# A change to a kernel

A Trainium2 kernel in raw Bass. Each change is traced through the code before it is run; then its result is given, and at the end why.

## The inputs

The reference program's inputs, by name, type and shape:

~~~text
L0_attn_a_hidden_states: float32 [4, 256, 512]
L0_attn_a_w_attn: float32 [512, 1536]
L0_attn_a_b_attn: float32 [1536]
L0_attn_a_w_proj: float32 [512, 512]
L0_attn_a_b_proj: float32 [512]
L0_attn_b_w_gate: float32 [1376, 512]
L0_attn_b_w_up: float32 [1376, 512]
L0_attn_b_w_down: float32 [512, 1376]
L0_ffn_gate_w: float32 [513, 3]
L0_ffn_gate_b: float32 [3]
L0_ffn_w1: float32 [3, 512, 512]
L0_ffn_b1: float32 [3, 512]
L0_ffn_w2: float32 [3, 512, 512]
L0_ffn_b2: float32 [3, 512]
~~~

## The kernel

This version passes the check below. Parts that the changes do not touch are left out, as marked.

~~~python
from contextlib import ExitStack
from typing import NamedTuple
import numpy as np
import concourse.bass as bass
from concourse import mybir
F32 = mybir.dt.float32
F32R = mybir.dt.float32r
BF16 = mybir.dt.bfloat16
U16 = mybir.dt.uint16
I32 = mybir.dt.int32
ALU = mybir.AluOpType
ACT = mybir.ActivationFunctionType
# ... lines 13 to 29 left out
def need(eng, signal, step, k):
    if signal.count(step, k) > 0:
        eng.wait_ge(signal.sem, signal.count(step, k))
# ... lines 33 to 72 left out
class MLPSignals(NamedTuple):
# ... lines 74 to 84 left out
    mask: Signal
# ... lines 86 to 94 left out
def bf16_parts(a, n):
    out = []
    for _ in range(n):
        top = (a.astype(np.float32).view(np.uint32) & 0xFFFF0000).view(np.float32)
        out.append((top.view(np.uint32) >> 16).astype(np.uint16))
        a = a - top.astype(np.float64)
# ... lines 101 to 114 left out
def build(nc, x_in, w_attn, b_attn, w_proj, b_proj, w_gate, w_up, w_down,
          gate_w, gate_b, w1_in, b1_in, w2_in, b2_in, k_alibi, q_alibi, out):
    B, S, D = x_in.shape
# ... lines 118 to 120 left out
    T = B * S // P
    TB = S // P
    E = w1_in.shape[0]
    I = w_gate.shape[1]
# ... lines 125 to 140 left out
    with ExitStack() as ctx:
# ... lines 142 to 147 left out
        def sb(name, shape, dt, offset=None):
# ... lines 149 to 151 left out
            if offset is None:
# ... lines 153 to 214 left out
        W = 4 * KC * D * E
        LATE = 2 * W
        FFN_AT = LATE + W
        FFN_SIZE = 41344
        G_AT = FFN_AT + FFN_SIZE
        H_AT = G_AT + W
# ... lines 221 to 264 left out
        w2_first = split_weight("w2_first", W, LATE)
        w1_second = split_weight("w1_second", G_AT, H_AT)
# ... lines 267 to 328 left out
        ps = ctx.enter_context(nc.psum_tensor("ps", [P, 8, 512], F32))
# ... lines 330 to 376 left out
        group = GroupSignals(scaled=sig("route_scaled", 2), sums=sig("route_sums", 1), taken=sig("route_taken", 1),
# ... lines 378 to 380 left out
        route1 = Route(*rows1, [group, group.later(1)])
        route2 = Route(*rows1.later(T), [group.later(2), group.later(3)])
# ... lines 383 to 389 left out
        mlp = MLPSignals(row=sig("mlp_row", 1), hT_ps=sig("mlp_hT_ps", 1), hT=sig("mlp_hT", 2),
                         hT_low=sig("mlp_hT_low", 1), gate=sig("mlp_gate", 1), up=sig("mlp_up", 2),
                         silu=sig("mlp_silu", 1), size=sig("mlp_size", 1), probe=sig("mlp_probe", 2 + 3 * len(STEPS)),
                         pick=sig("mlp_pick", 7), check=sig("mlp_check", 1), mask=sig("mlp_mask", 2), prod=sig("mlp_prod", 2),
# ... lines 394 to 397 left out
        w1_high, w1_low, w2_high, w2_low = (sig(n, E) for n in ("w1_high", "w1_low", "w2_high", "w2_low"))
# ... lines 399 to 412 left out
        HT_BANK, Y_BANK, AT_BANK = 6, 7, (4, 5)
        FIRST_HT_BANKS = (5, 4)
        FIRST_W2 = (2, 0, 1)
        PROD_BANK = (6, 4, 3)
        CHECK_BANK = 7
        gate_ps = ps[:, 0:3, :].rearrange("p b n -> p (b n)")[:, 0:I]
        up_ps = ps[:, 3:6, :].rearrange("p b n -> p (b n)")[:, 0:I]
        check_ps = ps[0:1, CHECK_BANK, 0:1]
# ... lines 421 to 441 left out
        def _(sp):
# ... lines 443 to 513 left out
            load_experts(w2_in, w2_first[0], w2_here, FIRST_W2)
# ... lines 515 to 523 left out
            load_experts(w1_in, w1_second[0], w1_here, range(E))
# ... lines 525 to 533 left out
        def _(pool):
# ... lines 535 to 591 left out
            def scale_route(norm, route, k):
                first, last = GROUPS[k]
                ts = slice(first * TB, last * TB)
                need(pool, norm.rstd, last * TB - 1, 3)
                need(pool, route.mag, last * TB - 1, 1)
                nc.gpsimd.tensor_tensor(abs_n[:, ts], abs_sum[:, ts], ln_rstd[:, ts],
                                        ALU.mult).then_inc(route.groups[k].scaled.sem, 1)
                need(pool, route.logit, last * TB - 1, E)
                nc.gpsimd.tensor_tensor(logits_n[:, ts, :], logits[:, ts, :],
                                        ln_rstd[:, ts].unsqueeze(2).broadcast_to([P, (last - first) * TB, E]),
                                        ALU.mult).then_inc(route.groups[k].scaled.sem, 1)
            def weight_low(weight, w_high, w_low, use, e):
                need(pool, w_high, use, e + 1)
                raw, low, high = weight
                for c in range(KC):
                    last = nc.gpsimd.tensor_tensor(low[:, e, c], raw[:, e, c], high[:, e, c].bitcast(F32),
                                                   ALU.subtract)
                last.then_inc(w_low.sem, 1)
# ... lines 610 to 621 left out
            scale_route(norm2, route1, 0)
            for t in range((B - 2) * TB, T):
                norm_rstd(norm2, t)
            scale_route(norm2, route1, 1)
# ... lines 626 to 636 left out
            for n in range(T):
# ... lines 638 to 641 left out
                if n == T - 3:
                    scale_route(norm4, route2, 0)
                elif n == T - 2:
                    weight_low(w1_second, w1_high, w1_low, 1, 0)
            norm_rstd(norm4, T - 1)
            scale_route(norm4, route2, 1)
        @block.scalar
        def _(act):
# ... lines 650 to 686 left out
                    nc.scalar.activation(abs_junk[:, :], gate_v[:, 0:D, e], ACT.Copy,
                                         accum_out=gate_sum[:, e:e + 1]).then_inc(gate_ok, 1)
                    act.wait_ge(gate_ok, e + 1)
                nc.scalar.mul(gate_mean[:, :], gate_sum[:, :], -1.0 / D).then_inc(gate_ok, 1)
                act.wait_ge(gate_ok, E + 1)
                for e in range(E):
                    nc.scalar.activation(gate_v[:, 0:D, e], gate_v[:, 0:D, e], ACT.Identity,
                                         bias=gate_mean[:, e:e + 1]).then_inc(gate_ok, 1)
            def second_weights(w2, use, es=range(E)):
                for e in es:
                    weight_high(w2, w2_here, w2_high, use, e)
            def attend(b):
                for g in range(NG):
                    need(act, sT_ps, b, g + 1)
                    if g >= 2:
# ... lines 702 to 711 stand in the diff
                    for n in range(2):
                        normal_row(norm2, n, ffn1.row)
                    for n in range(2):
                        ffn_turned(ffn1, n, FIRST_HT_BANKS[n])
                if b >= 1:
                    magnitudes(norm2, route1, (b - 1) * TB + 1)
            def magnitudes(norm, route, t):
                need(act, norm.stat, t, 2)
                need(act, route.mag, t - 1, 1)
                nc.scalar.activation(abs_junk[:, :], x_sb[:, t, :], ACT.Abs, scale=-1.0, bias=ln_moments[:, t, 0:1],
                                     accum_out=abs_sum[:, t:t + 1]).then_inc(route.mag.sem, 1)
            def normal_row(norm, n, done):
                need(act, norm.rstd, n, 3)
                nc.scalar.activation(h_cur[:, n % 2, :], x_sb[:, n, :], ACT.Identity, scale=ln_rstd[:, n:n + 1],
                                     bias=ln_shift[:, n:n + 1]).then_inc(done.sem, 1)
# ... lines 727 to 787 left out
            for e in range(E):
                weight_high(w1_first, w1_here, w1_high, 0, e)
# ... lines 790 to 792 left out
            def ffn_act(ffn, norm, route, ending):
                for n in range(1, T + 2):
# ... lines 795 to 799 left out
                    if n < T and (n > 1 or ffn is ffn2):
# ... lines 801 to 813 left out
            def to_mlp(n):
# ... lines 815 to 817 left out
                        normal_row(norm3, row, mlp.row)
                    act.wait_ge(wg_here, 32)
                    for c in range(KC):
                        nc.scalar.copy(wg_hi[:, c], wg_raw[:, c]).then_inc(wg_high, 1)
                elif n == T + 1:
                    need(act, ffn1.mix, T - 1, 5)
                    need(act, ffn1.pre, T - 1, 2)
                    for c in range(KC):
                        nc.scalar.copy(wg_end_hi[c][:, :], wg_end_raw[:, c, :]).then_inc(wg_end_high, 1)
                    for row in range(3):
                        mlp_row(row)
            def mlp_row(n):
                need(act, mlp.hT_ps, n, 1)
                high, low, whole = turned(n)
                row_ps = ps[:, row_bank(n), :].rearrange("p (c t) -> p c t", c=KC)
                nc.scalar.copy(high, row_ps).then_inc(mlp.hT.sem, 1)
# ... lines 834 to 839 stand in the diff
            second_weights(w2_first, 0, FIRST_W2[1:])
            ffn_act(ffn1, norm2, route1, to_mlp)
            def sizes(n):
                rows, size = size_rows(n)
                if n == 0:
                    act.wait_ge(first_gate, 1)
                    nc.scalar.activation(rows[:, 0:IM], gate_ps[:, 0:IM], ACT.Silu).then_inc(first_silu, 1)
                need(act, mlp.gate, n, 1)
                need(act, mlp.prod, n - 2, 2)
                part = slice(IM if n == 0 else 0, I)
                nc.scalar.activation(rows[:, part], gate_ps[:, part], ACT.Silu).then_inc(mlp.silu.sem, 1)
                if n == 0:
                    act.wait_ge(first_silu, 1)
                need(act, mlp.silu, n, 1)
                nc.scalar.activation(size[:, :], rows[:, :], ACT.Abs,
# ... lines 855 to 873 left out
            for n in range(T):
# ... lines 875 to 882 left out
                if n >= 2:
                    magnitudes(norm4, route2, n - 2)
            route_exp(route2.groups[0], *GROUPS[0])
            for e in range(E):
                if e == E - 1:
                    need(act, mlp.prod, T - 2, 2)
                weight_high(w1_second, w1_here, w1_high, 1, e)
# ... lines 890 to 897 left out
            second_weights(w2_second, 1, range(E - 1))
            act.wait_ge(wd_read, 1)
            second_weights(w2_second, 1, (E - 1,))
            ffn_act(ffn2, norm4, route2, lambda n: None)
        @block.vector
        def _(dve):
# ... lines 904 to 943 left out
            def residue(b, f):
# ... lines 945 to 949 left out
                for i in range(2):
                    last = nc.vector.scalar_tensor_tensor(
# ... lines 952 to 976 left out
            def attend(b):
                def normalise(g):
                    need(dve, oTr_ps, b, g + 1)
                    o = work[g % 2][:, S:2 * S].rearrange("p (j h e) -> p j h e", j=TB, h=G)
                    nc.vector.reciprocal(rden[:, g % 2, :].rearrange("p (j h) -> p j h", j=TB),
                                         o[:, :, :, HD]).then_inc(rden_ok.sem, 1)
                    need(dve, rden_ok, b, g + 1)
                    scale = rden[:, g % 2, :].rearrange("p (j h) -> p j h", j=TB).unsqueeze(3)
                    nc.vector.tensor_tensor(
                        o_tok[:, :, g * G * HD:(g + 1) * G * HD].rearrange("p j (h d) -> p j h d", h=G),
                        o[:, :, :, 0:HD], scale.broadcast_to([P, TB, G, HD]), ALU.mult).then_inc(norm_ok.sem, 1)
                for g in range(NG):
                    need(dve, pv_ps, b, g + 1)
                    nc.vector.tensor_copy(outT[:, g % 2, :], work[g % 2][:, 0:S]).then_inc(outT_ok.sem, 1)
                    if g >= 1:
                        normalise(g - 1)
                    if b >= 1 and g < 2:
                        norm_stats(norm2, (b - 1) * TB + g)
# ... lines 995 to 1007 stand in the diff
                            i = (2, 4, 6, 7).index(g)
                            logit_row(route1, (b - 1) * TB + i // E, i % E)
                    elif b >= 2 and g >= 2:
                        logit_row(route1, (b - 1) * TB + (g - 2) // E, (g - 2) % E)
                    if b + 2 < B and g == 3:
                        if b == 0:
                            dve.wait_ge(x_rest, 16)
                        ln_moments_of(b + 2)
                    elif b + 2 < B and g == 5:
                        ln_rows(b + 2)
                normalise(NG - 1)
                if b == 1:
                    for e in (1, 2):
                        logit_row(route1, (b - 1) * TB + 1, e)
            def x_plus(b, j):
# ... lines 1023 to 1030 left out
            def logit_row(route, t, e):
                need(dve, route.logit, t, e)
                if t == 0 and e == 0:
                    dve.wait_ge(gate_ok, 2 * E + 1)
                nc.vector.scalar_tensor_tensor(out=junk[:, :], in0=x_sb[:, t, :], scalar=1.0,
                                               in1=gate_v[:, 0:D, e], op0=ALU.mult, op1=ALU.mult,
                                               accum_out=logits[:, t, e:e + 1]).then_inc(route.logit.sem, 1)
            def logit_rows(route, t):
                for e in range(E):
                    logit_row(route, t, e)
# ... lines 1041 to 1080 left out
            def steady(b, g):
                if g == 0:
                    value(b, 0)
                elif g == 1:
# ... lines 1085 to 1087 left out
                elif g == 2:
                    turned_heads_low(b - 1, 1)
                    value(b, 1)
                elif g == 3:
                    for j in range(TB):
                        turned_rows_low(b + 1, j)
                elif g == 5:
                    residue(b + 1, 0)
                elif g == 6:
# ... lines 1097 to 1106 left out
            class Router:
                def __init__(self, route, k, bank, column):
                    self.route, self.group = route, route.groups[k]
                    self.first, self.last = GROUPS[k]
                    self.nb = self.last - self.first
                    self.t0, self.t1 = self.first * TB, self.last * TB
                    self.nt = self.t1 - self.t0
                    self.sums = ps[:, bank, column:column + (2 + E) * self.nb]
                def post(self, ins):
                    links[0] += 1
                    ins.then_inc(route_chain, 1)
                def link(self, ins):
                    self.post(ins)
                    dve.wait_ge(route_chain, links[0])
                def row(self, i, n):
                    return tiny[:, i, 0:n]
                def tiles(self, i):
                    return self.row(i, self.nt * E).rearrange("p (b j e) -> p b j e", b=self.nb, j=TB)
                def take_sums(self):
                    need(dve, self.group.sums, 0, 1)
                    nc.vector.tensor_copy(self.row(1, (2 + E) * self.nb), self.sums).then_inc(self.group.taken.sem, 1)
                def scores(self):
                    nb, nt, row, link, post = self.nb, self.nt, self.row, self.link, self.post
                    tt, ts = nc.vector.tensor_tensor, nc.vector.tensor_scalar
                    need(dve, self.group.taken, 0, 1)
                    vis, text_ = row(1, nb), row(1, 2 * nb)[:, nb:2 * nb]
                    ahead = row(1, (2 + E) * nb)[:, 2 * nb:].rearrange("p (b e) -> p b e", b=nb)
                    link(ts(row(2, nb), vis, 1.0 / (VISION * D), 1e-8, ALU.mult, ALU.add))
                    link(nc.vector.reciprocal(row(3, nb), row(2, nb)))
                    link(nc.vector.scalar_tensor_tensor(out=row(4, nb), in0=text_, scalar=1.0 / ((S - VISION) * D),
                                                        in1=row(3, nb), op0=ALU.mult, op1=ALU.mult))
                    rg = row(5, nb * E).rearrange("p (b e) -> p b e", b=nb)
                    link(tt(rg, row(4, nb).unsqueeze(2).broadcast_to([P, nb, E]),
                            gate_v[:, D:D + 1, :].broadcast_to([P, nb, E]), ALU.mult))
                    link(tt(rg, rg, gate_bias[:, :].unsqueeze(1).broadcast_to([P, nb, E]), ALU.add))
                    self.token = row(6, nb * E).rearrange("p (b e) -> p b e", b=nb)
                    post(tt(self.token, ahead, rg, ALU.add))
                    need(dve, self.group.scaled, 0, 2)
                    link(tt(self.tiles(7), logits_n[:, self.t0:self.t1, :].rearrange("p (b j) e -> p b j e", b=nb),
                            rg.unsqueeze(2).broadcast_to([P, nb, TB, E]), ALU.add))
                    lg = row(7, nt * E).rearrange("p (t e) -> p t e", t=nt)
                    link(nc.vector.tensor_reduce(row(8, nt), lg, AX.X, ALU.max))
                    tt(row(0, nt * E).rearrange("p (t e) -> p t e", t=nt), lg,
                       row(8, nt).unsqueeze(2).broadcast_to([P, nt, E]),
                       ALU.subtract).then_inc(self.group.shifted.sem, 1)
                def ranks(self):
                    nb, row, link, post = self.nb, self.row, self.link, self.post
                    tt, ts = nc.vector.tensor_tensor, nc.vector.tensor_scalar
                    token = self.token
                    first_beats = row(11, 2 * nb).rearrange("p (b e) -> p b e", b=nb)
                    second_beats = row(12, nb)
                    post(tt(first_beats, token[:, :, 0:1].broadcast_to([P, nb, 2]), token[:, :, 1:3], ALU.is_ge))
                    link(tt(second_beats, token[:, :, 1], token[:, :, 2], ALU.is_ge))
                    rank = row(13, nb * E).rearrange("p (b e) -> p b e", b=nb)
                    post(nc.vector.scalar_tensor_tensor(out=rank[:, :, 0], in0=first_beats[:, :, 0], scalar=-1.0,
                                                        in1=first_beats[:, :, 1], op0=ALU.mult, op1=ALU.subtract))
                    post(tt(rank[:, :, 1], first_beats[:, :, 0], second_beats, ALU.subtract))
                    link(tt(rank[:, :, 2], first_beats[:, :, 1], second_beats, ALU.add))
                    self.has = row(14, 3 * nb * E).rearrange("p (s b e) -> p s b e", s=3, b=nb)
                    link(tt(self.has, rank.unsqueeze(1).broadcast_to([P, 3, nb, E]),
                            rank_of[:, :, :].unsqueeze(2).broadcast_to([P, 3, nb, E]), ALU.is_equal))
                    link(nc.vector.tensor_copy(experts[:, 0, self.first:self.last], self.has[:, 2, :, 0]))
# ... lines 1169 to 1177 stand in the diff
                    top = row(15, 2 * nt).rearrange("p (s t) -> p s t", s=2)
                    post(nc.vector.tensor_reduce(total, ex, AX.X, ALU.add))
                    post(nc.vector.tensor_reduce(least, ex, AX.X, ALU.min))
                    link(nc.vector.tensor_reduce(top[:, 0, :], ex, AX.X, ALU.max))
                    link(tt(two, total, least, ALU.subtract))
                    post(tt(top[:, 1, :], two, top[:, 0, :], ALU.subtract))
                    link(nc.vector.scalar_tensor_tensor(out=part, in0=total, scalar=1e-8, in1=two,
# ... lines 1185 to 1190 stand in the diff
                            (post if j < TB - 1 else link)(
                                tt(shares[s][:, :, j, :], top[:, s, j::TB].unsqueeze(2).broadcast_to([P, nb, E]),
                                   self.has[:, s, :, :], ALU.mult))
                def middle_weights(self):
                    nb, t0, t1, link, post = self.nb, self.t0, self.t1, self.link, self.post
                    tt, ts = nc.vector.tensor_tensor, nc.vector.tensor_scalar
                    shares = [coef[:, t0:t1, :].rearrange("p (b j) e -> p b j e", b=nb), self.tiles(16)]
                    link(tt(shares[0], shares[0], shares[1], ALU.add))
                    for s, out_expert in ((0, 0), (1, 2)):
                        post(tt(coef_mid[:, s, t0:t1].rearrange("p (b j) -> p b j", b=nb), shares[0][:, :, :, 1],
                                self.has[:, 2, :, out_expert].unsqueeze(2).broadcast_to([P, nb, TB]), ALU.mult))
                    dve.wait_ge(route_chain, links[0])
                    ts(coef_half[:, t0:t1], coef[:, t0:t1, 2], 0.5, None, ALU.mult).then_inc(self.group.coef.sem, 1)
            def low_part(dst, high, bank, signal):
                nc.vector.tensor_tensor(dst, ps[:, bank, :].rearrange("p (c t) -> p c t", c=KC),
                                        high.bitcast(F32), ALU.subtract).then_inc(signal.sem, 1)
            def weight_low(weight, w_high, w_low, use, e, place):
                need(dve, w_high, use, place + 1)
                raw, low, high = weight
                nc.vector.tensor_tensor(low[:, e], raw[:, e], high[:, e].bitcast(F32),
                                        ALU.subtract).then_inc(w_low.sem, 1)
# ... lines 1212 to 1214 left out
            router = Router(route1, 0, 7, 0)
            def last(g):
                if g == 0:
                    value(B - 1, 0)
                elif g == 1:
                    turned_heads_low(B - 2, 0)
                elif g == 2:
                    turned_heads_low(B - 2, 1)
                    value(B - 1, 1)
                elif g == 6:
                    router.take_sums()
            maxima(B - 1, last)
            for e in range(E):
                weight_low(w1_first, w1_high, w1_low, 0, e, e)
# ... lines 1229 to 1235 left out
            for e in range(2, 2 + E):
                logit_row(route1, (B - 2) * TB + e // E, e % E)
# ... lines 1238 to 1256 left out
            def second_bias(ffn, route, n):
                x = x_sb[:, n, :]
                if n == 0:
                    dve.wait_ge(b2_here, 16 if ffn is ffn1 else 32)
# ... lines 1261 to 1271 left out
            def finish(ffn, route, n, after):
# ... lines 1273 to 1282 left out
                if after is not None:
                    norm_stats(after, n)
            def ffn_dve(ffn, route, after, weights, rest, ending):
                router = Router(route, 1, HT_BANK, 0)
                for n in range(1, T + 2):
# ... lines 1288 to 1291 left out
                    if n < T and (n > 1 or ffn is ffn2):
# ... lines 1293 to 1295 left out
                    if n == 1:
                        weights()
                    if n == 2:
                        rest()
                        logit_rows(route, T - 2)
# ... lines 1301 to 1306 left out
                    if n == 2:
                        logit_rows(route, T - 1)
                    elif n == 3:
                        router.take_sums()
                        router.scores()
                        router.ranks()
                    elif n == 4:
                        router.weights()
                        router.middle_weights()
                    if n < T:
                        mix(ffn, route, n, 0)
            def second_weights(w2, use):
                for e in range(E):
                    weight_low(w2, w2_high, w2_low, use, e, e)
# ... lines 1321 to 1330 left out
            def first_w2_low(place):
                weight_low(w2_first, w2_high, w2_low, 0, FIRST_W2[place], place)
            first_w2_low(0)
            mix(ffn1, route1, 0, 0)
# ... lines 1335 to 1339 left out
            ffn_dve(ffn1, route1, norm3, lambda: first_w2_low(2), lambda: logit_row(route1, (B - 2) * TB + 1, 2),
                    gate_low)
            def search(n):
                k = [0]
                def link(ins):
                    ins.then_inc(mlp.pick.sem, 1)
                    k[0] += 1
                    need(dve, mlp.pick, n, k[0])
                rows, size = size_rows(n)
                need(dve, mlp.probe, n, mlp.probe.per)
                link(nc.vector.tensor_scalar(ladder[:, 0:1], minus_guess[:, n % 2:n % 2 + 1], -1.0, None, ALU.mult))
                link(nc.vector.tensor_scalar(short[:, :], probe_sum[:, n % 2:n % 2 + 1], -0.5, KEEP - I / 2,
                                             ALU.mult, ALU.add))
                need(dve, mlp.prodT_ps, n - 1, 3)
                link(nc.vector.scalar_tensor_tensor(out=mlp_prod[:, :], in0=size[:, :], scalar=ladder[:, 0:1],
                                                    in1=size[:, :], op0=ALU.is_lt, op1=ALU.mult))
                link(nc.vector.max(ladder[:, 1:1 + LADDER], mlp_prod[:, :]))
                link(nc.vector.scalar_tensor_tensor(out=pickout[:, :], in0=numbers[:, :], scalar=short[:, :],
                                                    in1=ladder[:, :], op0=ALU.is_equal, op1=ALU.mult,
                                                    accum_out=threshold[:, :]))
# ... lines 1360 to 1371 stand in the diff
                    search_bits(n)
                with dve.Else():
                    dve.sem_inc(mlp.slow.sem, SLOW)
                need(dve, mlp.slow, n, SLOW)
                nc.vector.tensor_tensor(rows[:, :], rows[:, :], mlp_flag[:, :], ALU.mult).then_inc(mlp.mask.sem, 1)
            def product(n):
                need(dve, mlp.mask, n, 2)
                need(dve, mlp.prodT_ps, n - 1, 3)
                for k, part in enumerate((slice(0, IM), slice(IM, I))):
                    need(dve, mlp.up, n, k + 1)
                    nc.vector.tensor_tensor(mlp_prod[:, part], size_rows(n)[0][:, part], up_ps[:, part], ALU.mult
                                            ).then_inc(mlp.prod.sem, 1)
            def search_bits(n):
                size = size_rows(n)[1]
                need(dve, mlp.pick, n, 7)
# ... lines 1387 to 1404 left out
                def link(ins):
# ... lines 1406 to 1411 left out
                link(nc.vector.tensor_scalar(mlp_flag[:, :], size[:, :], cut, None,
                                             ALU.is_ge, ALU.add, accum_out=cut_count[:, :]))
                link(nc.vector.tensor_scalar(surplus[:, :], cut_count[:, :], -float(KEEP), None, ALU.add))
                link(nc.vector.tensor_scalar(mlp_flag[:, :], size[:, :], cut, None, ALU.is_equal))
                link(nc.vector.tensor_tensor_scan(mlp_prod[:, :], mlp_flag[:, :], mlp_flag[:, :], 0.0,
                                                  ALU.add, ALU.bypass))
                link(nc.vector.scalar_tensor_tensor(out=mlp_flag[:, :], in0=mlp_prod[:, :], scalar=surplus[:, :],
                                                    in1=mlp_flag[:, :], op0=ALU.is_le, op1=ALU.mult))
                link(nc.vector.scalar_tensor_tensor(out=mlp_flag[:, :], in0=size[:, :], scalar=cut,
# ... lines 1421 to 1455 left out
                nc.vector.tensor_tensor(wu_lo[:, c], wu_raw[:, c], wu_hi[:, c].bitcast(F32),
                                        ALU.subtract).then_inc(wu_low, 1)
            nc.vector.tensor_copy(wu_end_hi[:, :, :], wu_end_raw[:, :, :]).then_inc(wu_high, 1)
            dve.wait_ge(wu_high, KC + 1)
            nc.vector.tensor_tensor(wu_end_lo[:, :, :], wu_end_raw[:, :, :], wu_end_hi[:, :, :].bitcast(F32),
                                    ALU.subtract).then_inc(wu_low, 1)
            dve.wait_ge(wd_here, 32)
            nc.vector.tensor_copy(wd_hi[:, :, :], wdT[:, SPLIT, :]).then_inc(wd_high, 1)
            dve.wait_ge(wd_high, 1)
            nc.vector.tensor_tensor(wd_lo[:, :, :], wdT[:, SPLIT, :], wd_hi[:, :, :].bitcast(F32),
                                    ALU.subtract).then_inc(wd_low, 1)
            router = Router(route2, 0, CHECK_BANK, 8)
            search(0)
            for n in range(T):
                if 1 <= n < T - 1:
# ... lines 1471 to 1494 stand in the diff
            ffn_dve(ffn2, route2, None, lambda: None, lambda: None, lambda n: None)
        @block.tensor
        def _(pe):
            def turn_rows(b):
                need(pe, h_ok, b, TB)
                for j in range(TB):
                    if b >= 1:
                        need(pe, v_out, b - 1, j + 1)
                    if b >= 2 and j == 0:
                        need(pe, oT_low, b - 2, TB)
                    for c in range(KC):
                        m = nc.tensor.transpose(row_banks(b)[j][:, c * P:(c + 1) * P],
                                                h_sb[:, j, c * P:(c + 1) * P], ident[:, :])
                    m.then_inc(hT_ps.sem, 1)
            projections = [(hT_ok, wqkv_high, rowsT_hi, wqkv_hi), (hT_ok, wqkv_low, rowsT_hi, wqkv_lo),
                           (hT_low, wqkv_high, rowsT_lo, wqkv_hi)]
            def value(b, j):
                if b >= 1 and j == 0:
                    need(pe, norm_ok, b - 1, NG - 1)
                elif b >= 1:
# ... lines 1515 to 1524 left out
            def turned_part(b, f, between=None):
# ... lines 1526 to 1528 left out
                elif b >= 1:
                    need(pe, hT_low, b, f + 1)
                for m in range(2):
                    if m == 1 and between is not None:
# ... lines 1533 to 1557 left out
            def diagonal(mask, n):
                return mask[:, :].unsqueeze(1).broadcast_to([P, n, P])
            def scores(b, g):
                if g % GHALF == 0:
                    need(pe, scat[g // GHALF], b, scat[g // GHALF].per)
                sl = slot[g % 2]
                if g >= 2:
                    need(pe, max_ok, b, 2 * (g - 1))
                nc.tensor.matmul(sl[:, 0, :].rearrange("p (h k) -> p h k", h=G), ident16[:, :], diagonal(maskS, G),
                                 start=True, stop=False, skip_group_check=True)
                for s in range(2):
                    nc.tensor.matmul(sl[:, 1 + s, :].rearrange("p (h k) -> p h k", h=2)[:, :, P:S], ident16[:, :],
                                     diagonal(maskS, 2), start=True, stop=False, skip_group_check=True)
                for i in range(G):
                    h = g * G + i
                    nc.tensor.matmul(sl[:, 0, i * P:(i + 1) * P], qst[0:SROWS, h, 0:P],
                                     kst[0:SROWS, h, 0:P], start=False, stop=True, skip_group_check=True)
                    m = nc.tensor.matmul(sl[:, 1 + i // 2, (i % 2) * S:(i % 2 + 1) * S],
                                         qst[0:SROWS, h, P:S], kst[0:SROWS, h, :],
                                         start=False, stop=True, skip_group_check=True)
                m.then_inc(s_ps.sem, 1)
# ... lines 1579 to 1584 left out
            def scores_t(b, g):
# ... lines 1586 to 1588 left out
                elif g == 1:
# ... lines 1590 to 1625 left out
            def route_sums(route, k, bank, column):
                first_b, last_b = GROUPS[k]
                nb = last_b - first_b
                need(pe, route.groups[k].scaled, 0, 2)
                first = abs_n[:, first_b * TB:last_b * TB:2]
                second = abs_n[:, first_b * TB + 1:last_b * TB:2]
                part = ps[:, bank, column:column + (2 + E) * nb]
                nc.tensor.matmul(part[:, 0:nb], vision[:, :], first, start=True, stop=True, skip_group_check=True)
                nc.tensor.matmul(part[:, nb:2 * nb], text[:, :], first, start=True, stop=False,
                                 skip_group_check=True)
                nc.tensor.matmul(part[:, nb:2 * nb], ones32[:, :], second, start=False, stop=True,
                                 skip_group_check=True)
                nc.tensor.matmul(part[:, 2 * nb:], first_row[:, :], logits_n[:, first_b * TB:last_b * TB:2, :],
                                 start=True, stop=True, skip_group_check=True
                                 ).then_inc(route.groups[k].sums.sem, 1)
# ... lines 1641 to 1647 left out
            def ffn_front(ffn, route, w1, use, n, ss=range(2)):
                i = n % 2
                b = n // TB
                if n == 0:
                    need(pe, w1_low, use, E)
                    need(pe, route.groups[0].rank, 0, 1)
                elif n == GROUPS[0][1] * TB:
# ... lines 1655 to 1675 left out
            def ffn_back(ffn, w2, use, m):
# ... lines 1677 to 1690 left out
                for k, (s, signal, a, part) in enumerate(products):
                    need(pe, signal, m, s + 1)
                    if m == 0 and part is low:
# ... lines 1694 to 1699 left out
            def ffn_pe(ffn, route, w1, w2, use, bank_free, ending):
                for n in range(1, T + 2):
# ... lines 1702 to 1705 left out
                    if n < T:
                        if n == 4:
                            need(pe, route.groups[1].taken, 0, 1)
                        if n > 1 or ffn is ffn2:
# ... lines 1710 to 1714 left out
                    if n == 3:
                        need(pe, ffn.hT_low, n, 1)
                        route_sums(route, 1, HT_BANK, 0)
                    if n < T:
                        ffn_front(ffn, route, w1, use, n)
            def attend(b):
                need(pe, nm_in, b, nm_in.per)
                need(pe, v_out, b, TB)
                for g in range(NG + 2):
# ... lines 1724 to 1727 left out
                    if 1 <= g <= NG:
# ... lines 1729 to 1731 left out
                        elif b == 0:
# ... lines 1733 to 1736 left out
                    if g == NG + 1 and b < B - 1:
                        scores(b + 1, 0)
# ... lines 1739 to 1754 left out
            for g in range(NG):
                scores(0, g)
# ... lines 1757 to 1761 left out
            for b in range(1, B - 1):
                value(b, 0)
                scores(b, 1)
                pe.wait_ge(norm_ok.sem, norm_ok.count(b - 1, NG))
                turn_heads(b - 1, 0, work[1])
                scores(b, 2)
# ... lines 1768 to 1770 left out
                scores(b, 3)
                turn_rows(b + 1)
                scores(b, 4)
                scores(b, 5)
                turned_part(b + 1, 0)
                scores(b, 6)
                turned_part(b + 1, 1)
                scores(b, 7)
# ... lines 1779 to 1785 left out
            scores(B - 1, 1)
            pe.wait_ge(norm_ok.sem, norm_ok.count(B - 2, NG))
            turn_heads(B - 2, 0, work[1])
            scores(B - 1, 2)
# ... lines 1790 to 1792 left out
            scores(B - 1, 3)
            scores(B - 1, 4)
            pe.wait_ge(v_out.sem, v_out.count(B - 1, TB))
            route_sums(route1, 0, 7, 0)
            for g in (5, 6, 7):
                scores(B - 1, g)
# ... lines 1799 to 1801 left out
            need(pe, route1.groups[0].taken, 0, 1)
# ... lines 1803 to 1807 left out
            ffn_front(ffn1, route1, w1_first, 0, 0, (0,))
            for j in range(TB):
                project_heads(B - 1, j)
            ffn_front(ffn1, route1, w1_first, 0, 0, (1,))
# ... lines 1812 to 1832 left out
                need(pe, mlp.hT, n, 2)
                need(pe, mlp.hT_low, n, 1)
                if n == 1:
                    pe.wait_ge(first_silu, 1)
                else:
                    need(pe, mlp.silu, n - 1, 1)
                for q in qs:
                    if n == 1 and q == QS - 1:
                        need(pe, mlp.silu, 0, 1)
                    if n == 0 and q == QS - 1:
                        pe.wait_ge(wg_end_low, KC)
                    last = wide(0, n, wg_hi, wg_lo, [w[:, :] for w in wg_end_hi], wg_end_lo, q)
                    if n == 0 and q == QS - 2:
                        last.then_inc(first_gate, 1)
                if qs[-1] == QS - 1:
                    last.then_inc(mlp.gate.sem, 1)
# ... lines 1849 to 1856 stand in the diff
                need(pe, mlp.prod, n - 1, 2)
                for q in range(QS):
                    if q == 1 and n >= 1:
                        check(n)
                    if n == 0 and q == QS - 1:
                        pe.wait_ge(wu_low, KC + 1)
                    last = wide(3, n, wu_hi, wu_lo, [wu_end_hi[:, c, :] for c in range(KC)], wu_end_lo, q)
                    if q >= QS - 2:
                        last.then_inc(mlp.up.sem, 1)
            def turn_product(n):
                need(pe, mlp.prod, n, 1)
                need(pe, mlp.hT, min(n + 3, T - 1), 2)
                for k in range(3):
                    if k == 2:
                        need(pe, mlp.prod, n, 2)
                    for c in range(4 * k, min(4 * k + 4, IC)):
# ... lines 1873 to 1876 left out
            def down(n):
# ... lines 1878 to 1890 left out
                for c in [*range(4, SPLIT.start), *range(SPLIT.stop, IC)]:
# ... lines 1892 to 1894 left out
                    elif c == SPLIT.stop:
                        need(pe, mlp.prodT, n, 6)
                    elif c == IC - 1:
                        need(pe, mlp.prodT, n, 7)
                    last = nc.tensor.matmul(ps[:, Y_BANK, :], prodT[0:m, c, :], wdT[0:m, c, :],
                                            start=False, stop=(c == IC - 1))
                last.then_inc(mlp.y_ps.sem, 1)
            ffn_pe(ffn1, route1, w1_first, w2_first, 0, lambda n: need(pe, x_add, B - 1, n),
                   lambda: turn_row(0))
            turn_row(1)
            turn_row(2)
            pe.wait_ge(wg_low, KC)
            gate(0, range(QS))
            gate(1, range(QS))
            need(pe, mlp.hT, 2, 2)
            pe.wait_ge(wu_low, KC)
            for n in range(T):
# ... lines 1912 to 1917 stand in the diff
                    gate(2, (0,))
                    need(pe, ffn1.y_add, T - 1, 1)
                    check(0)
                    gate(2, range(1, QS))
                elif n + 2 < T:
                    gate(n + 2, range(QS))
                if n == T - 3:
                    need(pe, route2.groups[0].taken, 0, 1)
                if n == T - 1:
                    ffn_front(ffn2, route2, w1_second, 1, 0)
                if n == 0:
                    pe.wait_ge(wd_here, 32)
                turn_product(n)
                down(n)
            ffn_pe(ffn2, route2, w1_second, w2_second, 1, lambda n: need(pe, mlp.y_add, T - 1, n - 1), lambda: None)
# ... lines 1933 to 1942 left out
    B, S, D = arrays["in_" + _INS[0]].shape
# ... lines 1944 to 1955 left out
~~~

## The check

Each version is built for the chip and then run in the instruction-level simulator with its race detector on. The run must end, and the outputs must be finite and agree with the reference within bounds. A version can fail by a data race, a semaphore race, a deadlock, NaN or inf, wrong values, a read of memory that it has not written, or a refusal by the build. The simulator fills memory that was never written with NaN and refuses most reads of bytes that still belong to an earlier tile.

## Change 1, to the kernel above

~~~diff
--- before.py
+++ after.py
@@ -702,10 +702,8 @@
                         need(act, pv_ps, b, g - 1)
                     nc.scalar.activation(probsT[:, g % 2, :].rearrange("p (k n) -> p k n", k=3), slot[g % 2],
                                          ACT.Exp).then_inc(exp_ok.sem, 1)
-                    if b == B - 1 and g == 3:
+                    if b == B - 1 and g == 5:
                         route_exp(route1.groups[0], *GROUPS[0])
-                    if b == B - 1 and g == 4:
-                        second_weights(w2_first, 0, FIRST_W2[:1])
                     if b >= 1 and g == 5:
                         magnitudes(norm2, route1, (b - 1) * TB)
                 if b == B - 1:
@@ -834,6 +832,7 @@
                 nc.scalar.copy(whole, row_ps).then_inc(mlp.hT.sem, 1)
                 if n + 2 < T:
                     normal_row(norm3, n + 2, mlp.row)
+            second_weights(w2_first, 0, FIRST_W2[:1])
             functions(ffn1, 0, 0)
             normal_row(norm2, 2, ffn1.row)
             need(act, y_ps, B - 1, TB)
@@ -995,13 +994,14 @@
                     if b == B - 1:
                         if g == 2:
                             router.scores()
-                        elif g == 3:
+                        elif g in (3, 7):
+                            logit_row(route1, (b - 1) * TB, (g - 3) // 4)
+                        elif g == 4:
                             router.ranks()
-                        elif g in (4, 7):
-                            logit_row(route1, (b - 1) * TB, (g - 4) // 3)
                         elif g == 5:
-                            router.weights()
+                            router.tops()
                         elif g == 6:
+                            router.shares()
                             router.middle_weights()
                     elif b == 1:
                         if g in (2, 4, 6, 7):
@@ -1169,9 +1169,11 @@
                     ts(experts[:, 1, self.first:self.last], self.has[:, 2, :, 2], -1.0, 2.0,
                        ALU.mult, ALU.add).then_inc(self.group.rank.sem, 1)
                 def weights(self):
-                    nb, nt, t0, t1, row, link, post = (self.nb, self.nt, self.t0, self.t1, self.row, self.link,
-                                                       self.post)
-                    tt, ts = nc.vector.tensor_tensor, nc.vector.tensor_scalar
+                    self.tops()
+                    self.shares()
+                def tops(self):
+                    nt, row, link, post = self.nt, self.row, self.link, self.post
+                    tt = nc.vector.tensor_tensor
                     need(dve, self.group.exp, 0, 1)
                     ex = row(10, nt * E).rearrange("p (t e) -> p t e", t=nt)
                     total, least, best, two, part, inverse = (row(i, nt) for i in (1, 2, 3, 4, 5, 6))
@@ -1185,6 +1187,10 @@
                                                         op0=ALU.mult, op1=ALU.add))
                     link(nc.vector.reciprocal(inverse, part))
                     link(tt(top, top, inverse.unsqueeze(1).broadcast_to([P, 2, nt]), ALU.mult))
+                def shares(self):
+                    nb, nt, t0, t1, link, post = self.nb, self.nt, self.t0, self.t1, self.link, self.post
+                    tt = nc.vector.tensor_tensor
+                    top = self.row(15, 2 * nt).rearrange("p (s t) -> p s t", s=2)
                     shares = [coef[:, t0:t1, :].rearrange("p (b j) e -> p b j e", b=nb), self.tiles(16)]
                     for s in range(2):
                         for j in range(TB):
@@ -1360,12 +1366,10 @@
                 link(nc.vector.tensor_scalar(mlp_flag[:, :], size[:, :], threshold[:, :], None, ALU.is_ge, ALU.add,
                                              accum_out=cut_count[:, :]))
                 link(nc.vector.tensor_scalar(failed[:, :], cut_count[:, :], float(KEEP), None, ALU.not_equal))
-            def keep_mask(n, then):
+            def keep_mask(n):
                 rows, size = size_rows(n)
                 need(dve, mlp.check, n, 1)
                 nc.vector.tensor_copy(failures[0:1, :], check_ps).then_inc(mlp.mask.sem, 1)
-                if then is not None:
-                    then()
                 need(dve, mlp.mask, n, 1)
                 some = dve.value_load(failures[0:1, 0:1], min_val=0, max_val=P)
                 with dve.If(some > 0):
@@ -1471,24 +1475,25 @@
                     mlp_add(n - 1)
                 if n == T - 1:
                     ffn_low(ffn2, 0, HT_BANK)
-                keep_mask(n, router.take_sums if n == T - 3 else None)
+                keep_mask(n)
                 product(n)
+                if n == T - 3:
+                    router.take_sums()
+                    router.scores()
+                    router.ranks()
+                elif n == T - 1:
+                    logit_rows(route2, T - 3)
                 keep_product(n)
-                if n == T - 2:
-                    for e in range(1, E):
-                        weight_low(w1_second, w1_high, w1_low, 1, e, e)
                 if n + 1 < T:
                     search(n + 1)
-                if n == T - 2:
+                if 1 <= n < T - 2:
+                    logit_rows(route2, n - 1)
+                elif n == T - 2:
+                    weight_low(w1_second, w1_high, w1_low, 1, 1, 1)
                     mlp_add(n)
-                if 1 <= n < T - 1:
-                    logit_rows(route2, n - 1)
-                if n == T - 3:
-                    router.scores()
-                    router.ranks()
-                elif n == T - 2:
-                    router.weights()
-                    router.middle_weights()
+                    weight_low(w1_second, w1_high, w1_low, 1, 2, 2)
+            router.weights()
+            router.middle_weights()
             mix(ffn2, route2, 0, 0)
             second_weights(w2_second, 1)
             mlp_add(T - 1)
@@ -1849,8 +1854,6 @@
             def check(n):
                 need(pe, mlp.pick, n, 7)
                 need(pe, mlp.y_add, n - 1, 1)
-                if n == T - 3:
-                    route_sums(route2, 0, CHECK_BANK, 8)
                 nc.tensor.matmul(check_ps, failed[:, :], ones32[:, 0:1], start=True, stop=True,
                                  skip_group_check=True).then_inc(mlp.check.sem, 1)
             def up(n):
@@ -1912,6 +1915,8 @@
                 if n == T - 1:
                     ffn_turn(ffn2, 0, HT_BANK)
                 up(n)
+                if n == T - 3:
+                    route_sums(route2, 0, CHECK_BANK, 8)
                 if n + 3 < T:
                     turn_row(n + 3)
                 if n == 0:
~~~

### Trace

1. The diff in order.
- ACT `attend`, b = B-1: `route_exp` moves from g == 3 to g == 5, and the first `second_weights(w2_first, ...)` leaves g == 4.
- ACT main body: that `second_weights` now stands before `functions(ffn1, 0, 0)` (semaphore `w2_high`).
- DVE `attend`, b = B-1: scores at g=2, a logit at 3 and 7, ranks at 4, `tops` at 5, `shares` and `middle_weights` at 6.
- `weights` is split into `tops` and `shares` (rows of `tiny`, `coef`).
- `keep_mask` loses its `then`, which ran `take_sums` at n = T-3.
- DVE MLP loop: `take_sums`, `scores`, `ranks` follow `product`; the logit rows, `weight_low` and `weights` are re-placed.
- PE: `route_sums(route2, 0, CHECK_BANK, 8)` moves from the head of `check(T-3)` to after `up(T-3)` (bank 7, semaphore `sums`).

2. Shapes. Pool scales group 0 before `for t in range((B - 2) * TB, T)`. `ffn_pe` waits for group 1 `taken` at `n == 4`, and `ffn_front` takes group 1 at `GROUPS[0][1] * TB`. With TB = 2 this agrees with B = 4, T = 8 and groups (0,2), (2,4). The definition of GROUPS is left out; the numbers below use this.

3. Can the later `route_exp` lock `attend`? DVE at g=5 first passes `need(dve, pv_ps, b, g + 1)`, the product that uses the exponentials of g=5. ACT has therefore issued exp(5), and `route_exp` is its next item. It depends on `shifted` from `scores` at g=2, earlier on DVE. No cycle.

4. Do split `tops` and `shares` lose a `tiny` row? `ranks` reads `self.token` (row 6) and `row(1)` is read by `scores`. `tops` overwrites rows 1, 2 and 4 to 6, but only at g=5, after `ranks` at g=4. `shares` rebuilds `top` from row 15 with the same shape. The last write there is `link(tt(top, top, inverse...))`, which waits for completion. `has` (row 14) and `tiles(16)` are not touched between. The names that `shares` uses, `nb, nt, t0, t1, link, post, tt`, are all bound. This closes.

5. Logits in `attend`: g=3 gives (3-3)//4 = 0, and g=7 gives 1. Later `range(2, 2 + E)` gives row 4 expert 2, then row 5 experts 0 and 1, and the `rest` lambda gives row 5 expert 2. The in-order count `need(dve, route.logit, t, e)` is met.

6. Does the first W2 half arrive? ACT now performs it after `attend`, before `FIRST_W2[1:]`. DVE `first_w2_low(0)` waits for `w2_high` count 1 and then runs `mix`. ACT's part waits for the load `w2_here`; the body of `weight_high` is left out, but its call order is still expert 2, 0, 1. It precedes `functions(ffn1, 0, 0)`, so it does not depend on the mix. Closed on the printed lines.

7. MLP logits: now n = 1..5 give rows 0..4. At n = 7, `logit_rows(route2, T - 3)` gives row 5, and `ffn_dve` gives 6 and 7. The order has no gap. Pool's group 0 needs row 3, issued at n = 4. `mlp_add(5)` precedes row 5. Closed.

8. W1 low parts: at n=6 DVE does experts 1 and 2 with places 1 and 2, and Pool does expert 0. The `w1_high` of expert 2 waits for `mlp.prod` (T-2, 2), which DVE's `product(6)` gave before. PE needs all E only in `ffn_front(ffn2, ...)` at n=7. `mlp_add(6)` between them waits for `down(6)`, which needs no W1. No cycle. `weights()` after the loop waits for `exp`, whose `shifted` came at n=5.

9. Could `take_sums` at n=5 deadlock? DVE passes `product(5)`, needing `up` 5, which PE completes before `route_sums`. `route_sums` waits for `scaled` 2. The old place waited for the same count even earlier on PE. PE then runs `gate(7)` and waits for `need(pe, route2.groups[0].taken, 0, 1)` before `turn_product(5)` and `down(5)`. DVE reaches `take_sums` with nothing of those needed. So the sums are also safe from `down(5)` overwriting the bank.

10. Bank 7 at n=5. `CHECK_BANK = 7` and `Y_BANK` is 7. In `up(5)`, at q=1, PE runs `check(5)`: it waits `pick` and `y_add` 4, then writes `check_ps` = `ps[0:1, 7, 0:1]` and increments `mlp.check`. DVE then runs `nc.vector.tensor_copy(failures[0:1, :], check_ps)`, a read of bank 7 in quadrant 0. Formerly `route_sums` stood before the check matmul, so its writes completed before `mlp.check` rose, and `take_sums` followed the copy on DVE. What now orders the copy against the moved writes into `part = ps[:, 7, 8:8+(2+E)*nb]`, here columns 8 to 17 on partitions of every quadrant?

11. Candidates, one by one. The remaining q of `up(5)` write banks 4 and 5 and print no wait on DVE; `need(pe, mlp.prod, n - 1, 2)` is for row 4, before the copy. `route_sums` waits only for `scaled`. Pool's `scaled` needs `rstd` 3, `mag` 3 and `logit` 3; the logit is issued at n=4. Pool may also have done the norm of row 4, whose `mlp_add(4)` stands before `keep_mask(5)`. ACT's `magnitudes(norm4, route2, 3)` follows lines left out, and no printed wait there is on `mlp.mask` or on `prod` 5; `sizes` waits for `prod` n-2. The first signal after the copy is `mlp.mask`, and the printed PE code never waits on it. On PE `prod` 5 is first waited for in `turn_product(5)`, after `route_sums`.

12. Columns differ, 0 against 8 to 17, so no value is overwritten, and `start=True` clears bits and not data. But the Trainium skill's PSUM page states that a TensorE write and a VectorE read of one bank and quadrant together collide even at disjoint columns, and that PSUM must be guarded by bank and quadrant. In time the copy probably runs under the remaining matmuls of `up(5)`, but no semaphore makes it so: DVE may be late.

13. The later bank accesses: `take_sums` waits for `sums`, and `down(5)` for `taken`. `check(6)` waits for `y_add` 5. Those hold. Only the copy against `route_sums` stays open.

14. Forecast. Routing arithmetic, counts and waits elsewhere close, and no deadlock or unwritten read appears. The one fault is the PE write to bank 7 after `up(T-3)` unordered with DVE's read of `check_ps`. It would be reported as a race if banks are compared as wholes or conflicts are judged by ordering; if only bytes or actual overlap count, the version passes.

Verdict before the run: it fails with a data race (chance of passing: 36 in 100).

### Result

The version failed with a data race.

~~~text
PsumBankConflict: PSUM bank conflict (core 0): PE WRITE(ps) and the earlier DVE READ(ps) both use PSUM bank 7, partitions 0-31, and nothing orders them: the earlier instruction is DVE instruction #647 and engine PE is only synchronized with DVE instructions through #646.
Prior Instruction I-3254 : DVE TensorCopy wait:S[mlp_check]>=6 out=[dt.int32@failures_98_set:[[1, 1], [1, 1]]] in=[dt.float32@ps_set+3584:[[4096, 1], [1, 1]]]  update:S[mlp_mask]++1
Current Instruction I-7849 :  PE Matmult wait:S[route_scaled]>=6 out=[dt.float32@ps_set+3592:[[4096, 128], [1, 2]]] in=[dt.float32@abs_n_64_set:[[8, 128], [2, 2]], dt.float32@vision_76_set:[[128, 128], [1, 128]]] start_tensor_calc=True stop_tensor_calc=True tile_size=(128, 128) tile_position=(0, 0) 
~~~

## Trying a fix

Steps 10 to 12 found it: DVE #647, the copy of `check_ps` at offset 3584, has no order before I-7849, `route_sums` at 3592. PE knows DVE only through #646. A repair must make PE wait for that copy's `mlp.mask` increment.

~~~diff
--- before.py
+++ after.py
@@ -1917,4 +1917,5 @@
                 up(n)
                 if n == T - 3:
+                    need(pe, mlp.mask, n, 1)
                     route_sums(route2, 0, CHECK_BANK, 8)
                 if n + 3 < T:
~~~

The copy gives the first of two `mlp.mask` increments of row T-3, so the wait orders all of `route_sums` after the read. `check(T-3)` is already issued inside `up(T-3)`, so no cycle arises. The row's second increment follows DVE's own wait for the first, so it should not race with the new wait. A fault hidden behind this one, in the moved routing or in left-out lines, remains the main risk. Chance of passing: 84 in 100.

The patched version passed the check.

The pass confirms the missing order and the wait that supplies it; the patched version was not run on a chip. The added wait cures the fault. It gives up the chance for `route_sums`, and PE work behind it, to run before the copy ends. The try's "must make PE wait for that copy's `mlp.mask` increment" is too narrow: `need(pe, mlp.prod, n, 1)` there, or `route_sums` back before the check matmul, would also order the pair.

## Why change 1 failed

The deciding rule, from the message and the Trainium skill's PSUM page, is bank and quadrant, not bytes. In the passing kernel `route_sums` preceded the check matmul, matmuls complete in order, and that matmul's increment released the copy through `need(dve, mlp.check, n, 1)`. On a chip an actual overlap raises `PSUM_COLLISION` and can corrupt the read. No run shown here tells whether the two would overlap in time there.

The trace in hindsight. The forecast was right, and by the real cause: steps 10 to 12 decided it, and they hold.

Step 2 assumed GROUPS from unprinted lines. The message supports nb = 2 and T = 8 through `[2, 2]` on `abs_n` with row stride 8. Step 11 left open ACT lines that are not printed; the message settles that they give no order. Step 14's doubt about bytes against banks is settled: the checker compares bank and partitions. Step 6 rested partly on the unprinted body of `weight_high`; the pass of the patched version supports it in the simulator. No second fault showed.

To carry over. When PSUM writes move past a matmul whose increment releases another engine's read, check every access to that bank and quadrant that the old position ordered, even at disjoint columns, and find a wait that covers the reader's completion.
